# A change to a kernel

A Trainium2 kernel in Tile for eight cores. Each change is traced through the code before it is run; then its result is given, and at the end why.

## The inputs

From the reference program:

~~~python
kernel_name = 'mk_seq_postln_d1_jaxref_r8_a94ffe'
~~~

The reference program's inputs, by name, type and shape, before any split over the cores:

~~~text
L0_attn_x: bfloat16 [16, 256, 128]
L0_attn_in_proj_w: bfloat16 [512, 128]
L0_attn_conv_w: bfloat16 [256, 1, 4]
L0_attn_conv_b: bfloat16 [256]
L0_attn_x_proj_w: bfloat16 [40, 256]
L0_attn_dt_proj_w: bfloat16 [256, 8]
L0_attn_dt_proj_b: bfloat16 [256]
L0_attn_A_log: bfloat16 [256, 16]
L0_attn_D: bfloat16 [256]
L0_attn_out_proj_w: bfloat16 [128, 256]
L0_attn_ln1_g: bfloat16 [128]
L0_attn_ln1_b: bfloat16 [128]
L0_attn_ln2_g: bfloat16 [128]
L0_attn_ln2_b: bfloat16 [128]
L0_attn_ffn_w1: bfloat16 [512, 128]
L0_attn_ffn_b1: bfloat16 [512]
L0_attn_ffn_w2: bfloat16 [128, 512]
L0_attn_ffn_b2: bfloat16 [128]
L0_ffn_Wg: bfloat16 [8, 128, 512]
L0_ffn_Wu: bfloat16 [8, 128, 512]
L0_ffn_Wd: bfloat16 [8, 512, 128]
~~~

## The kernel

This version passes the check below.

~~~python
import contextlib
import concourse.bass as bass
from concourse import mybir
BF = mybir.dt.bfloat16
F32 = mybir.dt.float32
FR = mybir.dt.float32r
AF = mybir.ActivationFunctionType
OP = mybir.AluOpType
ET = mybir.EngineType
MESH = ("core_a", "core_b", "hbm")
def input_shard_spec():
    return {"L0_attn_x": (MESH, None, None)}
def bc(ap, axis, n):
    a = ap.unsqueeze(axis)
    shp = list(a.shape)
    shp[axis] = n
    return a.to_broadcast(shp)
def flat(ap):
    return ap.rearrange("p a b -> p (a b)")
NR = 16
ORDER = """
dD cev0 z0@3 u01 ax0_1@5 crep0_0 ax0_0@4 u00 ax0_2@2 crep0_1 bev0 lx1 utr01@1 e0_0 dg00_0 utr00@6 crep0_2 dg00_2 uev01 e0_1
lt1@0 uev00 ax0_3@7 crep0_3 hev1 e0_2 dbx0@4 dg00_8 dbx2@1 e0_3 scan0 dbx1@6 ax0_5@5 emid0 ax0_4@0 dg01_0 e0_5 ax0_7@2 scan1
in1_0@7 e0_4 dbx5@4 dg01_8 e0_7 ax0_8@5 ax0_6@0 scan2 e0_8 ax0_9@6 dbx3@2 cmul0 e0_6 in1_1 ax0_11@5 vecs2 e0_9 cmul1/1 dbx4@1
scan3 ax0_15@0 e0_11 carry1 carry0 ax0_10@6 carry2 e0_15 cmul2 in1_2 ax0_12@5 e0_10 scan4 in1_3 ax0_14@0 e0_12 carry3 ax0_13@2
cmul3 dbx8@6 e0_14 scan5 ysum0@5 e0_13 dbx6@1 cmul4 ysum1 ldS ysum2 scan6 ysum3 dbx7@0 cmul5 ysum4 sx1 scan7 dbx9@2 sz0 pb1@4
carry6 ldP cmul6 scan8 pd1@1 carry5 dbx10@7 carry4 sp1 scan9 carry7 ysum5 cmul7 dbx13@3 ldE ax1_1@0 ax1_2@6 scan10 ax1_4@1
cmul9 dbx12@2 ysum6 emid1 ysum7 e1_4 u10 cmul8 dbx11@7 y0 e1_1 utr10@1 scan11 o0@5 e1_2 ax1_14@0 cmul10 uev10/1 ysum8@6 e1_14
s1a0 dbx14@1 u11 cev1/1 ysum9 s1g0 cmul11 bev1 scan12 ax1_11@7 crep1_0 ax1_3@0 e1_11 crep1_1 ax1_9@4 ysum10 dg10_0 e1_3 crep1_2
s1e0 ysum11 scan13 ax1_0@7 e1_9 crep1_3 ax1_7@2 dbx15@0 e1_0 cmul12 ax1_8@4 scan14 e1_7 dbx19@3 ax1_5@7 e1_8 ax1_6@2 s1b0
ysum12 e1_5 scan15 cmul14 ax1_13@4 e1_6 dbx16@1 ax1_10@7 e1_13 ax1_15@2 cmul13/1 dg11_8 dbx17@0 e1_10 cmul15/1 ysum13 xh0 e1_15
ysum14 scan16 ysum15 dg10_8 t10@4 f1b0@7 h20 res0 utr11@2 y1 f10 uev11/1 dg11_0 dbx20@4 scan17 ra0 o1@1 ax1_12@2 f20 cmul16
e1_12 s1a1 dbx18@6 s2a0 ldM s1g1 z1@7 s2g0 s1e1 scan18 s1b1 ysum16@0 carry16 cmul17 sz1 xh1 dbx22@2 s2e0 scan19 t11@6 res1
f1b1@7 h21 s2b0 ysum17 f11 cmul18 x20 dbx21@6 ra1 scan20 t20@3 mi0@5 x2T0 f21 carry19 cmul19 g0_0@7 u0_0@3 s2a1 s0_0 scan21
g0_1@4 ysum18 c0_0 carry20 u0_1@7 carry17 carry18 ysum19 s0_1 m0_0/2 s2g1 dbx24@3 cmul20/1 c0_1 dbx23@6 s2e1 scan22 ysum20
g0_2@4 s2b1 u0_2@7 s0_2 d0_0 m0_1/1 cmul21 g0_3@2 c0_2 x21 g0_4@4 scan23 d0_1 s0_3 t21@1 g0_5@7 carry22 s0_4 cmul22 ysum21
u0_5@2 x2T1 scan24 s0_5 dbx25@4 dbx28@6 c0_5 cmul23 u0_4@1 u0_3@7 carry23/1 c0_4 m0_5/1 ysum22 dbx26@2 cmul24/1 c0_3 m0_2/2
ysum23 carry21/1 scan25 g0_6@3 g0_7@1 s0_6 u0_7@7 m0_3/2 d0_2 s0_7 y2 u0_6@3 scan26 dbx27@4 c0_7 o2@0 m0_4/2 d0_3 c0_6 mi1@1
g1_0@7 s1a2 g1_1@3 m0_7/1 s1_0 g1_2@2 m0_6/2 s1g2 scan27 d0_4 s1_1 d0_5 dbx30@7 s1_2 u1_0@3 cmul26 s1e2 d0_6 scan28 c1_0
dbx31@4 u1_1@2 u1_2@3 s1b2 c1_1 cmul27/1 d0_7 dbx29@6 cmul28 cmul25/1 c1_2 ysum24@2 xh2 scan29 ysum25 t12@3 ysum26 m1_0/2 h22
ysum27 ysum28 scan30 f1b2@3 f12 cmul29 d1_0 ra2 res2 g1_3@6 scan31 g1_4@7 s1_3 m1_1/2 f22 ysum29 s1_4 u1_4@3 cmul30/1 u1_3@6
c1_4 cmul31/1 g1_5@4 m1_2/2 u1_5@7 s3a0 c1_3 s2a2 ysum30 s3g0 s2g2 ysum31 s3e0 s1_5 s2e2 m1_3/1 g1_6@3 s3b0 u1_6@6 y3 s1_6 d1_1
s2b2 m1_5 d1_2 c1_6 m1_4/2 d1_3 ob0 o3@4 g1_7@2 x22 u1_7@3 s1a3 s1_7 m1_6/1 t22@7 send0 mi2@6 d1_4 s1g3 x2T2/1 d1_5 s1e3 m1_7
d1_6 s1b3 g2_0@5 u2_0@0 s2_0 xh3 g2_1@2 g2_2@7 c2_0 t13@3 f1b3@5 h23/1 res3 s2_1 d1_7 m2_0/1 f13 s2_2 s3a1 u2_2@0 ra3/1 u2_1@3
g2_3@2 c2_1 m2_2 u2_3@7 f23 s2_3 g2_4@5 m2_1/2 s3g1 s2a3 u2_4@3 c2_3 s3e1 s2g3 d2_0 s2e3 g2_5@0 s2_4 m2_3/1 g2_6@2 s2b3 c2_4
d2_1 g2_7@7 s3b1 x23 s2_6 u2_6@5 m2_4/1 u2_7@3 s2_7 ob1 t23@4 u2_5@2 x2T3/1 c2_7 d2_2 send1 m2_6 d2_3 s2_5 mi3@1 g3_0@7 d2_4
m2_7/2 s3_0 m2_5 g3_1@4 u3_1@3 s3_1 u3_0@5 d2_5 m3_0 d2_6 d2_7 m3_1 g3_2@0 g3_3@7 s3a2 s3_2 u3_2@2 s3g2 g3_4@4 s3e2 s3_3 u3_4@5
m3_2 s3b2 u3_3@3 s3_4 g3_5@0 m3_3 u3_5@7 c3_4 g3_6@2 ob2 s3_5 d3_0 m3_4/2 u3_6@4 s3_6 g3_7@3 m3_5 u3_7@5 s3_7 d3_1 send2 d3_2
c3_7 m3_6 d3_3 d3_4 m3_7/1 d3_5 d3_6 d3_7 s3a3 s3g3 s3e3 s3b3 ob3 send3
"""
def kernel(tc, ins, outs):
    nc = tc.nc
    V, G, S, T, Y = nc.vector, nc.gpsimd, nc.scalar, nc.tensor, nc.sync
    I = {k.replace("L0_attn_", "").replace("L0_ffn_", ""): v for k, v in ins.items()}
    out = outs[0]
    NS, L, D, DI, N = 2, 256, 128, 256, 16
    EPS = 1e-5
    with contextlib.ExitStack() as es:
        cp = es.enter_context(tc.tile_pool(name="const", bufs=1))
        wk = es.enter_context(tc.tile_pool(name="work", bufs=2))
        st = es.enter_context(tc.tile_pool(name="stat", bufs=4))
        dr = es.enter_context(tc.tile_pool(name="dr", bufs=2, space=bass.MemoryType.DRAM))
        ps = es.enter_context(tc.tile_pool(name="ps", bufs=1, space=bass.MemoryType.PSUM))
        def ct(shape, dt, name):
            return cp.tile(shape, dt, name=name)
        bank = {"warm": 0, "pwt": 1, "pwx": 2, "lt0": 3, "pc": 4, "w_t": 2, "wo_t": 4, "in0_0": 5, "pd0": 6, "pb0": 7}
        def pt(name, shape, dt):
            tag = "bank%d" % bank[name]
            return ps.tile(shape, dt, name=tag, tag=tag, bufs=1)
        ms = tc.manual_schedule(engines={ET.PE, ET.Activation, ET.DVE, ET.Pool, ET.SP})
        ms.__enter__()
        x_sb = ct([128, NS, 2, D], BF, "x_sb")
        wn = ct([128, 4, 128], BF, "wn")
        cwr = wk.tile([128, N, L], BF, name="crep")[:].rearrange("p n t -> p (n t)")[:, 0:4 * DI].rearrange("p (o k) -> p o k", k=4)
        alog = ct([128, 2, N], BF, "alog")
        lnv = ct([128, 4], BF, "lnv")
        vec = ct([128, 2], BF, "vec")
        brow = ct([128, 2, 2, 128], BF, "brow")
        G.memset(brow[:], 0.0)
        xpn = ct([40, DI], BF, "xpn")
        dtw = ct([128, 2, 8], BF, "dtw")
        won = ct([128, DI], BF, "won")
        w1n = ct([128, 4, D], BF, "w1n")
        w2n = ct([128, 512], BF, "w2n")
        b1 = ct([128, 128], BF, "b1")
        b2 = ct([128, D], BF, "b2")
        G.memset(b1[:], 0.0)
        G.memset(b2[:], 0.0)
        wg = ct([128, 8, 512], BF, "wg")
        wu = ct([128, 8, 512], BF, "wu")
        wd = ct([128, 8, 512], BF, "wd")
        def colvec(eng, dst, k):
            eng.dma_start(out=dst, in_=I[k][:].unsqueeze(1))
        def colvecs(eng, dst, k):
            eng.dma_start(out=dst, in_=I[k][:].rearrange("(j p) -> p j", p=128))
        S.dma_start(out=wn[:], in_=I["in_proj_w"][:, :].rearrange("(p j) i -> p j i", j=4))
        S.dma_start(out=alog[:], in_=I["A_log"][:, :].rearrange("(j p) n -> p j n", p=128))
        G.dma_start(out=cwr, in_=bc(I["conv_w"][:, :, :].rearrange("c o k -> c (o k)"), 0, 128))
        Y.dma_start(out=x_sb[:, 0], in_=I["x"][0].rearrange("(h p) d -> p h d", h=2))
        Y.dma_start(out=xpn[:], in_=I["x_proj_w"][:, :])
        Y.dma_start(out=dtw[:], in_=I["dt_proj_w"][:, :].rearrange("(j p) r -> p j r", p=128))
        colvec(Y, lnv[:, 0:1], "ln1_g")
        colvec(Y, lnv[:, 1:2], "ln1_b")
        for i, name in enumerate(["conv_b", "dt_proj_b"]):
            Y.dma_start(out=brow[0:2, i], in_=bc(I[name][:].rearrange("(j p) -> j p", p=128), 0, 2))
        Y.dma_start(out=x_sb[:, 1], in_=I["x"][1].rearrange("(h p) d -> p h d", h=2))
        colvecs(Y, vec[:], "D")
        Y.dma_start(out=won[:], in_=I["out_proj_w"][:, :])
        Y.dma_start(out=w1n[:], in_=I["ffn_w1"][:, :].rearrange("(j p) d -> p j d", p=128))
        Y.dma_start(out=w2n[:], in_=I["ffn_w2"][:, :])
        colvec(Y, lnv[:, 2:3], "ln2_g")
        colvec(Y, lnv[:, 3:4], "ln2_b")
        Y.dma_start(out=b1[0:4], in_=I["ffn_b1"][:].rearrange("(f p) -> f p", f=4))
        Y.dma_start(out=b2[0:1], in_=I["ffn_b2"][:].unsqueeze(0))
        warm = ct([128, 512], BF, "warm")
        V.memset(warm[:], 0.0)
        ident = ct([128, 128], BF, "ident")
        G.memset(ident[:], 1.0)
        G.affine_select(out=ident[:], in_=ident[:], pattern=[[-1, 128]], compare_op=OP.is_equal,
                        fill=0.0, base=0, channel_multiplier=1)
        identr = ct([128, 128], FR, "identr")
        V.tensor_copy(out=identr[:], in_=ident[:])
        mhalf = ct([128, 2], F32, "mhalf")
        G.memset(mhalf[:], -0.5)
        zpad = ct([128, NS, 3], F32, "zpad")
        G.memset(zpad[:], 0.0)
        dA = ct([128, NR, 2, 2, 2, 128], F32, "dA")
        diagA = ct([128, 2, N, 128], FR, "diagA")
        sel = ct([128, 4, 128], BF, "sel")
        G.memset(sel[:], 1.0)
        G.affine_select(out=sel[:], in_=sel[:], pattern=[[-1, 4], [0, 128]], compare_op=OP.is_equal, fill=0.0, base=0,
                        channel_multiplier=1)
        G.memset(dA[:].rearrange("p r h n j t -> p (r h n j) t")[:, :, 0], 0.0)
        hT = ct([128, NS, 3 + L], FR, "hT")
        V.tensor_copy(out=hT[:, :, 0:3], in_=zpad[:])
        pw = pt("warm", [128, 512], F32)
        def dummy(k, n):
            for i in range(k):
                T.matmul(out=pw[:, 0:n], lhsT=warm[:, 0:128], rhs=warm[:, 0:n], start=True, stop=True)
        A = ct([128, 2, N], F32, "A")
        S.activation(out=A[:], in_=alog[:], func=AF.Exp)
        def ln_stats(src, nb=2):
            stt = st.tile([128, 2, 6], F32, name="stt")
            mv = st.tile([128, 2, 2], F32, name="mv")
            rs = st.tile([128, 2], F32, name="rs")
            for b in range(nb):
                V.bn_stats(out=stt[:, b], in_=src[:, b])
            for b in range(nb):
                V.bn_aggr(out=mv[:, b], in_=stt[:, b])
            V.tensor_scalar(out=rs[:, 0:nb], in0=mv[:, 0:nb, 1], scalar1=EPS, scalar2=None, op0=OP.add)
            rs2 = st.tile([128, 2], F32, name="rs2")
            G.tensor_tensor(out=rs2[:, 0:nb], in0=rs[:, 0:nb], in1=mhalf[:, 0:nb], op=OP.pow)
            return mv, rs2
        def ln_apply(dst, src, stats, nb=2):
            mv, rs2 = stats
            for b in range(nb):
                V.tensor_scalar(out=dst[:, b], in0=src[:, b], scalar1=mv[:, b, 0:1], scalar2=rs2[:, b:b + 1],
                                op0=OP.subtract, op1=OP.mult)
        wkT = ct([128, 2, 4, 128], FR, "wkT")
        wzT = ct([128, 2, 128], FR, "wzT")
        xpT = ct([128, 2, 40], FR, "xpT")
        dtwT = ct([8, 2, 128], BF, "dtwT")
        cdt = ct([128, 2, 256], FR, "cdt")
        lnf = ct([128, 4], F32, "lnf")
        vecf = ct([128, 2], F32, "vecf")
        diagD = ct([128, 2, 128], FR, "diagD")
        woT = ct([128, 2, 128], BF, "woT")
        w1T = ct([128, 4, 128], BF, "w1T")
        w2T = ct([128, 4, 128], BF, "w2T")
        state = [dict(), dict()]
        def h_norm(s, stats):
            state[s]["xh"] = wk.tile([128, 2, D], FR, name="xh", bufs=1)
            ln_apply(state[s]["xh"], x_sb[:, s], stats)
        def h_tr(s):
            p = pt("lt%d" % s, [128, 2, 128], FR)
            for b in range(2):
                T.transpose(out=p[:, b], in_=state[s]["xh"][:, b], identity=identr[:])
            state[s]["ph"] = p
        def h_evac(s, e="DVE"):
            o = hT[:, s, 3:].rearrange("p (b t) -> p b t", b=2)
            if e == "DVE":
                V.tensor_scalar(out=o, in0=state[s]["ph"][:], scalar1=lnf[:, 0:1], scalar2=lnf[:, 1:2], op0=OP.mult, op1=OP.add)
            else:
                S.activation(out=o, in_=state[s]["ph"][:], func=AF.Identity, scale=lnf[:, 0:1], bias=lnf[:, 1:2])
        def bias_mm(p, i):
            for j in range(2):
                T.matmul(out=p[:, j], lhsT=brow[:, i, j], rhs=flat(sel[:, 0:2]), start=(j == 0), stop=False, skip_group_check=True)
        def inproj(s, js=(0, 1), ks=range(4)):
            if js[0] == 0 and ks[0] == 0:
                state[s]["px"] = pt("in%d_0" % s, [128, 2, L], F32)
                bias_mm(state[s]["px"], 0)
            px = state[s]["px"]
            for j in js:
                for k in ks:
                    T.matmul(out=px[:, j], lhsT=wkT[:, j, k], rhs=hT[:, s, k:k + L], start=False, stop=(k == 3),
                             skip_group_check=True)
        def z_mm(s):
            pz = pt("z%d" % s, [128, 2, L], F32)
            state[s]["pz"] = pz
            for j in range(2):
                T.matmul(out=pz[:, j], lhsT=wzT[:, j], rhs=hT[:, s, 3:3 + L], start=True, stop=True)
        def silu_x(s):
            xc = wk.tile([128, 2, L], FR, name="xc")
            S.activation(out=xc[:], in_=state[s]["px"][:], func=AF.Silu)
            state[s]["xc"] = xc
        def silu_z(s):
            sz = wk.tile([128, 2, L], BF, name="sz")
            S.activation(out=sz[:], in_=state[s]["pz"][:], func=AF.Silu)
            state[s]["sz"] = sz
        def pd_mm(s):
            xc = state[s]["xc"]
            pd = pt("pd%d" % s, [128, 2, L], F32)
            state[s]["pd"] = pd
            bias_mm(pd, 1)
            for ji in range(2):
                for j in range(2):
                    T.matmul(out=pd[:, j], lhsT=cdt[:, ji, j * 128:(j + 1) * 128], rhs=xc[:, ji],
                             start=False, stop=(ji == 1), skip_group_check=True)
        def pb_mm(s):
            xc = state[s]["xc"]
            pb = pt("pb%d" % s, [128, 512], F32)
            state[s]["pb"] = pb
            pbv = pb[:, 0:32].rearrange("p (a n) -> p a n", a=2)
            for blk in range(2):
                for j in range(2):
                    T.matmul(out=pbv[:, blk], lhsT=xc[:, j, blk * 128:(blk + 1) * 128], rhs=xpT[:, j, 8:8 + N],
                             start=(j == 0), stop=(j == 1))
            for j in range(2):
                T.matmul(out=pb[0:N, 128:384], lhsT=xpT[:, j, 24:40], rhs=xc[:, j], start=(j == 0), stop=(j == 1))
        def b_evac(s):
            bt = wk.tile([128, 2, N], BF, name="bt")
            V.tensor_copy(out=bt[:], in_=state[s]["pb"][:, 0:32].rearrange("p (a n) -> p a n", a=2))
            dg = wk.tile([128, 2, N, 128], BF, name="dg")
            state[s].update(bt=bt, dg=dg)
        def c_evac(s, e="DVE"):
            state[s]["cc"] = wk.tile([N, L], BF, name="cc_", bufs=1)
            src = state[s]["pb"][0:N, 128:384]
            if e == "DVE":
                V.tensor_copy(out=state[s]["cc"][:], in_=src)
            else:
                S.copy(out=state[s]["cc"][:], in_=src)
        def c_rep(s, q):
            if q == 0:
                state[s]["cd"] = dr.tile([N, L], BF, name="cd")
                Y.dma_start(out=state[s]["cd"][:], in_=state[s]["cc"][:])
                state[s]["crep"] = wk.tile([128, N, L], BF, name="crep")
            Y.dma_start(out=state[s]["crep"][:, 4 * q:4 * q + 4], in_=bc(state[s]["cd"][4 * q:4 * q + 4, :], 0, 128))
        def diag_b(s, h, lo, hi):
            bt, dg = state[s]["bt"], state[s]["dg"]
            G.affine_select(out=dg[:, h, lo:hi], in_=bc(bt[:, h, lo:hi], 2, 128), pattern=[[0, hi - lo], [-1, 128]],
                            compare_op=OP.is_equal, fill=0.0, base=0, channel_multiplier=1)
        def softplus(s):
            pd = state[s]["pd"]
            dt_ = wk.tile([128, 2, L], FR, name="dt%d" % s, bufs=1)
            S.activation(out=dt_[:], in_=pd[:], func=AF.Softplus)
            state[s]["dt_"] = dt_
        def u_op(s, h):
            if "u" not in state[s]:
                state[s]["u"] = wk.tile([128, 2, L], BF, name="u", bufs=1)
                state[s]["uT"] = wk.tile([128, 2, 2, 128], BF, name="uT")
            t = slice(h * 128, h * 128 + 128)
            V.tensor_tensor(out=state[s]["u"][:, :, t], in0=state[s]["dt_"][:, :, t], in1=state[s]["xc"][:, :, t], op=OP.mult)
        def u_tr(s, h):
            u = state[s]["u"]
            pu = pt("utr%d%d" % (s, h), [128, 2, 128], BF)
            for j in range(2):
                T.transpose(out=pu[:, j], in_=u[:, j, h * 128:(h + 1) * 128], identity=ident[:])
            state[s]["pu", h] = pu
        def u_evac(s, h, e="DVE"):
            (V.tensor_copy if e == "DVE" else S.copy)(out=state[s]["uT"][:, h], in_=state[s]["pu", h][:])
        def diag_a(lo, hi):
            G.affine_select(out=diagA[:, :, lo:hi], in_=bc(A[:, :, lo:hi], 3, 128), pattern=[[0, 2], [0, hi - lo], [-1, 128]],
                            compare_op=OP.is_equal, fill=0.0, base=0, channel_multiplier=1)
        def ax_mm(s, n):
            pe = pt("ax%d_%d" % (s, n), [128, 2, 2, 128], F32)
            for j in range(2):
                T.matmul(out=pe[:, j], lhsT=diagA[:, j, n], rhs=state[s]["dt_"][:, j], start=True, stop=True)
            slot["e", s, n] = pe
        def exp1(s, n, direct=0):
            o = dA[:, (8 * s + n // 2) % NR, :, n % 2]
            if direct:
                for j in range(2):
                    S.activation(out=o[:, :, j, 1:], in_=state[s]["dt_"][:, j].bitcast(F32).rearrange("p (h t) -> p h t", h=2)[:, :, 1:],
                                 func=AF.Exp, scale=A[:, j, n:n + 1])
            else:
                S.activation(out=o[:, :, :, 1:], in_=slot["e", s, n][:].rearrange("p j h t -> p h j t")[:, :, :, 1:], func=AF.Exp)
        a0 = ct([128, 2, N, 2], F32, "a0")
        carry = ct([128, 2, N, 2], FR, "carry")
        def exps_mid(s):
            dt_ = state[s]["dt_"]
            for j in range(2):
                S.activation(out=a0[:, s, :, j], in_=A[:, j], func=AF.Exp, scale=dt_[:, j, 128:129].bitcast(F32))
        slot = {}
        def dbx(g):
            k, q = divmod(g, 8)
            s, h = divmod(k, 2)
            uT, dg = state[s]["uT"], state[s]["dg"]
            pb = pt("dbx%d" % g, [128, 4, 128], F32)
            pbv = pb[:].rearrange("p (n j) t -> p n j t", j=2)
            for j in range(2):
                T.matmul(out=pbv[:, :, j], lhsT=uT[:, h, j], rhs=dg[:, h, 2 * q:2 * q + 2],
                         start=(j == 0), stop=(h == 0), skip_group_check=True)
            if h:
                T.matmul(out=pb[:, :, 0], lhsT=identr[:], rhs=flat(carry[:, s, 2 * q:2 * q + 2]),
                         start=False, stop=True, skip_group_check=True)
            slot["b", g] = pb
        def scan(g):
            k, q = divmod(g, 8)
            s, hf = divmod(k, 2)
            h = wk.tile([128, 4, 128], BF, name="h", bufs=6)
            V.tensor_tensor_scan(out=flat(h[:]), data0=dA[:, (8 * s + q) % NR, hf].rearrange("p n j t -> p (n j t)"), data1=flat(slot["b", g][:]),
                                 initial=0.0, op0=OP.mult, op1=OP.add)
            slot["h", g] = h
        def cmul(g, e):
            k, q = divmod(g, 8)
            s, hf = divmod(k, 2)
            h = slot["h", g]
            hc = wk.tile([128, 4, 128], BF, name="hc", bufs=6)
            c = state[s]["crep"][:, 2 * q:2 * q + 2, hf * 128:(hf + 1) * 128]
            (V if e == "DVE" else G).tensor_tensor(
                out=hc[:].rearrange("p (n j) t -> p n j t", j=2), in0=h[:].rearrange("p (n j) t -> p n j t", j=2),
                in1=bc(c, 2, 2), op=OP.mult)
            slot["c", g] = hc
        def carry_op(g, e):
            k, q = divmod(g, 8)
            s = k // 2
            (V if e == "DVE" else G).tensor_tensor(out=flat(carry[:, s, 2 * q:2 * q + 2]), in0=flat(a0[:, s, 2 * q:2 * q + 2]),
                            in1=slot["h", g][:, :, 127], op=OP.mult)
        U = [dict(s=k // 2, t=slice((k % 2) * 128, (k % 2) * 128 + 128), x=x_sb[:, k // 2, k % 2]) for k in range(4)]
        def ysum(g):
            k, q = divmod(g, 8)
            u = U[k]
            hc = slot["c", g]
            if q == 0:
                u["py"] = pt("ysum%d" % g, [128, 2, 128], F32)
                for j in range(2):
                    T.matmul(out=u["py"][:, j], lhsT=diagD[:, j], rhs=state[u["s"]]["xc"][:, j, u["t"]],
                             start=(j == 0), stop=False, skip_group_check=True)
            py = flat(u["py"][:])
            for nn in range(2):
                T.matmul(out=py, lhsT=ident[:], rhs=flat(hc[:, 2 * nn:2 * nn + 2]), start=False,
                         stop=(q == 7 and nn == 1), skip_group_check=True)
        def post_y(k):
            u = U[k]
            u["y"] = wk.tile([128, 2, 128], BF, name="y")
            V.tensor_tensor(out=u["y"][:], in0=state[u["s"]]["sz"][:, :, u["t"]], in1=u["py"][:], op=OP.mult)
        def post_o(k):
            u = U[k]
            po = pt("o%d" % k, [128, D], F32)
            T.matmul(out=po[:], lhsT=ident[:], rhs=u["x"], start=True, stop=False, skip_group_check=True)
            for j in range(2):
                T.matmul(out=po[:], lhsT=u["y"][:, j], rhs=woT[:, j], start=False, stop=(j == 1), skip_group_check=True)
            u["po"] = po
        def st_a(k, src, rs):
            u = U[k]
            u[rs, "a"] = st.tile([128, 6], F32, name="stt")
            V.bn_stats(out=u[rs, "a"][:], in_=u[src][:])
        def st_g(k, rs):
            u = U[k]
            u[rs, "g"] = st.tile([128, 2], F32, name="mv")
            V.bn_aggr(out=u[rs, "g"][:], in_=u[rs, "a"][:])
        def st_e(k, rs):
            u = U[k]
            u[rs, "e"] = st.tile([128, 1], F32, name="rs")
            V.tensor_scalar(out=u[rs, "e"][:], in0=u[rs, "g"][:, 1:2], scalar1=EPS, scalar2=None, op0=OP.add)
        def st_b(k, rs):
            u = U[k]
            rs2 = st.tile([128, 1], F32, name="rs2")
            G.tensor_tensor(out=rs2[:], in0=u[rs, "e"][:], in1=mhalf[:, 0:1], op=OP.pow)
            u[rs] = (u[rs, "g"], rs2)
        def st_n(k, rs):
            u = U[k]
            mv, rs2 = u[rs]
            u[rs, "n"] = st.tile([128, 1], F32, name="nm")
            V.tensor_scalar(out=u[rs, "n"][:], in0=mv[:, 0:1], scalar1=rs2[:], scalar2=-1.0, op0=OP.mult, op1=OP.mult)
        def norm(dst, src, u, rs, e):
            mv, rs2 = u[rs]
            if e == "ACT":
                S.activation(out=dst[:], in_=src[:], func=AF.Identity, scale=rs2[:], bias=u[rs, "n"][:])
            else:
                V.tensor_scalar(out=dst[:], in0=src[:], scalar1=mv[:, 0:1], scalar2=rs2[:], op0=OP.subtract, op1=OP.mult)
        def post_xh2(k, e):
            u = U[k]
            u["xh2"] = wk.tile([128, D], BF, name="xh2")
            norm(u["xh2"], u["po"], u, "s1", e)
        def post_t1(k):
            u = U[k]
            u["ph2"] = pt("t1%d" % k, [128, 128], BF)
            T.transpose(out=u["ph2"][:], in_=u["xh2"][:], identity=ident[:])
        def post_h2(k, e="ACT"):
            u = U[k]
            u["h2"] = wk.tile([128, 128], BF, name="h2")
            if e == "ACT":
                S.activation(out=u["h2"][:], in_=u["ph2"][:], func=AF.Identity, scale=lnf[:, 2:3], bias=lnf[:, 3:4])
            else:
                V.tensor_scalar(out=u["h2"][:], in0=u["ph2"][:], scalar1=lnf[:, 2:3], scalar2=lnf[:, 3:4], op0=OP.mult, op1=OP.add)
        def post_f1b(k):
            U[k]["pf"] = pt("f1b%d" % k, [128, 4, 128], F32)
            T.matmul(out=U[k]["pf"][:], lhsT=b1[:], rhs=sel[:], start=True, stop=False, skip_group_check=True)
        def post_f1(k):
            u = U[k]
            for f in range(4):
                T.matmul(out=u["pf"][:, f], lhsT=w1T[:, f], rhs=u["h2"][:], start=False, stop=True, skip_group_check=True)
        def post_relu(k, e="ACT"):
            u = U[k]
            u["r"] = wk.tile([128, 4, 128], BF, name="r")
            if e == "ACT":
                S.activation(out=u["r"][:], in_=u["pf"][:], func=AF.Relu)
            else:
                V.tensor_scalar(out=u["r"][:], in0=u["pf"][:], scalar1=0.0, scalar2=None, op0=OP.max)
        def post_res(k):
            u = U[k]
            T.matmul(out=u["po"][:], lhsT=ident[:], rhs=u["x"], start=False, stop=False, skip_group_check=True)
            T.matmul(out=u["po"][:], lhsT=sel[:, 0], rhs=b2[:], start=False, stop=False, skip_group_check=True)
        def post_f2(k):
            u = U[k]
            for f in range(4):
                T.matmul(out=u["po"][:], lhsT=u["r"][:, f], rhs=w2T[:, f], start=False, stop=(f == 3), skip_group_check=True)
        def post_x2(k, e):
            u = U[k]
            u["x2"] = wk.tile([128, D], FR, name="x2")
            norm(u["x2"], u["po"], u, "s2", e)
        def post_t2(k):
            u = U[k]
            u["px2"] = pt("t2%d" % k, [128, 128], FR)
            T.transpose(out=u["px2"][:], in_=u["x2"][:], identity=identr[:])
        def post_x2T(k, e="ACT"):
            u = U[k]
            u["x2T"] = wk.tile([128, 128], BF, name="x2T")
            (S.copy if e == "ACT" else V.tensor_copy)(out=u["x2T"][:], in_=u["px2"][:])
        def moe_init(k):
            u = U[k]
            u["pa"] = pt("mi%d" % k, [128, D], F32)
            T.matmul(out=u["pa"][:], lhsT=identr[:], rhs=u["x2"][:], start=True, stop=False, skip_group_check=True)
        def moe_gu(k, i, which):
            u = U[k]
            w = (wg if which == "g" else wu)[:, i].rearrange("p (f j) -> p j f", j=4)
            p = pt("%s%d_%d" % (which, k, i), [128, 4, 128], F32)
            for q in range(4):
                T.matmul(out=p[:, q], lhsT=w[:, q], rhs=u["x2T"][:], start=True, stop=True)
            u[which, i] = p
        def moe_silu(k, i):
            u = U[k]
            u["sg", i] = wk.tile([128, 4, 128], BF, name="sg", bufs=5)
            S.activation(out=u["sg", i][:], in_=u["g", i][:], func=AF.Silu)
        def moe_copy(k, i):
            u = U[k]
            us = wk.tile([128, 4, 128], BF, name="us", bufs=4)
            S.copy(out=us[:], in_=u["u", i][:])
            u["u", i] = us
        def moe_m(k, i, e):
            u = U[k]
            u["hh", i] = wk.tile([128, 4, 128], BF, name="hh", bufs=6)
            (G if e == "Pool" else V).tensor_tensor(out=u["hh", i][:], in0=u["sg", i][:], in1=u["u", i][:], op=OP.mult)
        def moe_b(k, i):
            u = U[k]
            wdv = wd[:, i].rearrange("p (j h) -> p j h", j=4)
            for q in range(4):
                T.matmul(out=u["pa"][:], lhsT=u["hh", i][:, q], rhs=wdv[:, q], start=False, stop=(i == 7 and q == 3),
                         skip_group_check=True)
        def fin_ob(k, e):
            u = U[k]
            u["ob"] = wk.tile([128, D], BF, name="ob")
            norm(u["ob"], u["pa"], u, "s3", e)
        def fin_send(k):
            dst = flat(diagA[:, 0, 4 * k:4 * k + 4]).bitcast(BF).rearrange("p (r d) -> p r d", r=8)
            with tc.collective(replica_groups=[list(range(8))], shared_outs=[dst], sems=1) as cc:
                (recv,) = cc.sems
                cc.remote_dma_broadcast_einops(dst, U[k]["ob"][:], remote_sem=recv, repeat="R p f -> S p R f")
                cc.wait_inc(recv, 16, acquire=[dst])
            Y.dma_start(out=out[:, :, :].rearrange("(r s) (h p) d -> s h p r d", s=2, h=2)[k // 2, k % 2], in_=dst)
        def table(f):
            S.activation(out=spare[:], in_=mhalf[:, 0:1], func=f)
        spare = ct([128, 1], F32, "spare")
        pws = {}
        def w_tr():
            p = pt("w_t", [128, 2, 4, 128], BF)
            pws["w"] = p
            for j in range(4):
                T.transpose(out=p[:, 0, j], in_=w1n[:, j], identity=ident[:])
                T.transpose(out=p[:, 1, j], in_=w2n[:, j * 128:(j + 1) * 128], identity=ident[:])
        def wo_tr():
            p = pt("wo_t", [128, 2, 128], BF)
            pws["o"] = p
            for j in range(2):
                T.transpose(out=p[:, j], in_=won[:, j * 128:(j + 1) * 128], identity=ident[:])
        def w_ev(i, e):
            (S.copy if e == "ACT" else V.tensor_copy)(out=(w1T, w2T)[i][:], in_=pws["w"][:, i])
        def wo_ev(e):
            (S.copy if e == "ACT" else V.tensor_copy)(out=woT[:], in_=pws["o"][:])
        dummy(5, 512)
        dummy(1, 256)
        pwt = pt("pwt", [128, 4, 128], BF)
        for j in range(4):
            T.transpose(out=pwt[:, j], in_=wn[:, j], identity=ident[:])
        def fold(j):
            V.tensor_tensor(out=wkT[:, j].rearrange("i k (p q) -> i k p q", q=4),
                            in0=bc(pwt[:, :, j * 32:(j + 1) * 32].rearrange("i q p -> i p q"), 1, 4),
                            in1=cwr[:, j * 128:(j + 1) * 128].rearrange("i (p q) k -> i k p q", q=4), op=OP.mult)
        dummy(2, 512)
        p = pt("pwx", [128, 4, 128], BF)
        for j in range(2):
            T.transpose(out=p[0:8, j], in_=dtw[:, j], identity=ident[:])
        for j in range(2):
            T.transpose(out=p[:, 2 + j, 0:40], in_=xpn[:, j * 128:(j + 1) * 128], identity=ident[0:40, 0:40])
        S.copy(out=dtwT[:], in_=p[0:8, 0:2])
        S.copy(out=xpT[:], in_=p[:, 2:4, 0:40])
        table(AF.Silu)
        st0 = ln_stats(x_sb[:, 0])
        h_norm(0, st0)
        h_tr(0)
        V.tensor_scalar(out=A[:], in0=A[:], scalar1=-1.0, scalar2=None, op0=OP.mult)
        V.tensor_copy(out=lnf[:, 0:2], in_=lnv[:, 0:2])
        fold(0)
        h_evac(0)
        fold(1)
        diag_a(0, 4)
        diag_a(4, 8)
        diag_a(8, 12)
        dummy(2, 128)
        pc = pt("pc", [128, 2, 256], F32)
        for j in range(2):
            T.matmul(out=pc[:, j], lhsT=xpn[0:8, j * 128:(j + 1) * 128], rhs=flat(dtwT[:]), start=True, stop=True)
        V.tensor_copy(out=cdt[:], in_=pc[:])
        inproj(0)
        wo_tr()
        w_tr()
        st1 = ln_stats(x_sb[:, 1])
        silu_x(0)
        V.tensor_copy(out=vecf[:], in_=vec[:])
        wo_ev("DVE")
        w_ev(0, "DVE")
        w_ev(1, "DVE")
        V.tensor_copy(out=wzT[:].rearrange("i j (p q) -> i j p q", q=4),
                      in_=pwt[:, :, 64:128].rearrange("i q (j p) -> i j p q", j=2))
        diag_a(12, 16)
        pd_mm(0)
        pb_mm(0)
        softplus(0)
        dummy(1, 512)
        def load_experts(h):
            e = slice(2 * h, 2 * h + 2)
            Y.dma_start(out=wg[:, e], in_=I["Wg"][e].rearrange("e h f -> h e f"))
            Y.dma_start(out=wu[:, e], in_=I["Wu"][e].rearrange("e h f -> h e f"))
            Y.dma_start(out=wd[:, e], in_=I["Wd"][e].rearrange("e (p j) h -> p e (j h)", j=4))
        def diag_d():
            for j in range(2):
                V.tensor_scalar(out=diagD[:, j], in0=ident[:], scalar1=vecf[:, j:j + 1], scalar2=None, op0=OP.mult)
        def vecs2():
            V.tensor_copy(out=lnf[:, 2:4], in_=lnv[:, 2:4])
        DA, AD, PD = ("DVE", "ACT"), ("ACT", "DVE"), ("Pool", "DVE")
        E = {
            "bev0": lambda v: b_evac(0), "bev1": lambda v: b_evac(1), "hev1": lambda v: h_evac(1),
            "cev0": lambda v: c_evac(0), "cev1": lambda v: c_evac(1, DA[v]),
            "z0": lambda v: z_mm(0), "z1": lambda v: z_mm(1), "sx1": lambda v: silu_x(1),
            "sz0": lambda v: silu_z(0), "sz1": lambda v: silu_z(1), "pd1": lambda v: pd_mm(1), "pb1": lambda v: pb_mm(1),
            "sp1": lambda v: softplus(1), "emid0": lambda v: exps_mid(0), "emid1": lambda v: exps_mid(1),
            "ldS": lambda v: table(AF.Silu), "ldP": lambda v: table(AF.Softplus), "ldE": lambda v: table(AF.Exp),
            "ldM": lambda v: table(AF.Silu), "dD": lambda v: diag_d(), "lx1": lambda v: h_norm(1, st1), "lt1": lambda v: h_tr(1),
            "vecs2": lambda v: vecs2(),
        }
        def on(name, f, *a, forms=None):
            E[name] = (lambda v: f(*a, forms[v])) if forms else (lambda v: f(*a))
        for i, (j, ks) in enumerate([((0,), (0, 1)), ((0,), (2, 3)), ((1,), (0, 1)), ((1,), (2, 3))]):
            on("in1_%d" % i, inproj, 1, j, ks)
        for s in range(2):
            for q in range(4):
                on("crep%d_%d" % (s, q), c_rep, s, q)
            for h in range(2):
                on("u%d%d" % (s, h), u_op, s, h)
                on("utr%d%d" % (s, h), u_tr, s, h)
                on("uev%d%d" % (s, h), u_evac, s, h, forms=DA)
                for lo, hi in [(0, 2), (2, 8), (8, 16)] if s == h == 0 else [(0, 8), (8, 16)]:
                    on("dg%d%d_%d" % (s, h, lo), diag_b, s, h, lo, hi)
            for n in range(N):
                on("ax%d_%d" % (s, n), ax_mm, s, n)
                on("e%d_%d" % (s, n), exp1, s, n, forms=(0, 1))
        for g in range(32):
            on("dbx%d" % g, dbx, g)
            on("scan%d" % g, scan, g)
            on("carry%d" % g, carry_op, g, forms=PD)
            on("cmul%d" % g, cmul, g, forms=PD)
            on("ysum%d" % g, ysum, g)
        for k in range(4):
            for name, f in [("y", post_y), ("o", post_o), ("t1", post_t1), ("f1b", post_f1b), ("f1", post_f1),
                            ("res", post_res), ("f2", post_f2), ("t2", post_t2), ("mi", moe_init),
                            ("send", fin_send)]:
                on("%s%d" % (name, k), f, k)
            for name, f, rs in [("xh", post_xh2, "s1"), ("x2", post_x2, "s2"), ("ob", fin_ob, "s3")]:
                on("%s%d" % (name, k), f, k, forms=DA)
                on("%sn%d" % (rs, k), st_n, k, rs)
            for name, f in [("h2", post_h2), ("ra", post_relu), ("x2T", post_x2T)]:
                on("%s%d" % (name, k), f, k, forms=AD)
            for rs, src in [("s1", "po"), ("s2", "po"), ("s3", "pa")]:
                on("%sa%d" % (rs, k), st_a, k, src, rs)
                on("%sg%d" % (rs, k), st_g, k, rs)
                on("%se%d" % (rs, k), st_e, k, rs)
                on("%sb%d" % (rs, k), st_b, k, rs)
            for i in range(8):
                kk = "%d_%d" % (k, i)
                on("g" + kk, moe_gu, k, i, "g")
                on("u" + kk, moe_gu, k, i, "u")
                on("s" + kk, moe_silu, k, i)
                on("c" + kk, moe_copy, k, i)
                on("m" + kk, moe_m, k, i, forms=("DVE", "DVE", "Pool"))
                on("d" + kk, moe_b, k, i)
        tasks = []
        for w in ORDER.split():
            w, _, b = w.partition("@")
            name, _, v = w.partition("/")
            tasks.append((name, int(v or 0)))
            if b:
                bank[name] = int(b)
        for name, v in tasks:
            E[name](v)
            if name == "crep0_3":
                load_experts(0)
                load_experts(1)
            if name == "crep1_3":
                load_experts(2)
                load_experts(3)
        ms.__exit__(None, None, None)
~~~

## The check

Each version is built for the chip and then run in the instruction-level simulator with its race detector on. The run must end, and the outputs must be finite and agree with the reference within bounds. A version can fail by a data race, a semaphore race, a deadlock, NaN or inf, wrong values, a read of memory that it has not written, or a refusal by the build. The simulator fills memory that was never written with NaN and refuses most reads of bytes that still belong to an earlier tile. Tile gives a tile its slot at its first write; tiles of one tag take their slots in the order in which the code first writes them, while other ready work may be reordered; a deadlock over slots is found when the kernel is built. The race detector takes semaphore waits and drains, with what follows from them, as order. Queue order serves between TensorE's matmuls and transposes, except in the row-tile case below; on another engine it does not order a compute instruction's write after an earlier compute instruction's read, whatever the distance. It also counts as data races, when nothing orders them, two engines on one PSUM bank and 32-partition quadrant, reads included; two matmuls from different row tiles of one tiling mode into one bank and quadrant; and two Pool instructions in which different Q7 cores both read or both write the same 16 partitions, the cores being counted from each operand's start partition. A wait on an engine's compute instruction covers its earlier compute instructions. Most reads of SBUF or PSUM bytes last written under another tensor's name are refused, padding included.

## Change 1, to the kernel above

~~~diff
--- before.py
+++ after.py
@@ -19,34 +19,34 @@
     return ap.rearrange("p a b -> p (a b)")
 NR = 16
 ORDER = """
-dD cev0 z0@3 u01 ax0_1@5 crep0_0 ax0_0@4 u00 ax0_2@2 crep0_1 bev0 lx1 utr01@1 e0_0 dg00_0 utr00@6 crep0_2 dg00_2 uev01 e0_1
-lt1@0 uev00 ax0_3@7 crep0_3 hev1 e0_2 dbx0@4 dg00_8 dbx2@1 e0_3 scan0 dbx1@6 ax0_5@5 emid0 ax0_4@0 dg01_0 e0_5 ax0_7@2 scan1
-in1_0@7 e0_4 dbx5@4 dg01_8 e0_7 ax0_8@5 ax0_6@0 scan2 e0_8 ax0_9@6 dbx3@2 cmul0 e0_6 in1_1 ax0_11@5 vecs2 e0_9 cmul1/1 dbx4@1
-scan3 ax0_15@0 e0_11 carry1 carry0 ax0_10@6 carry2 e0_15 cmul2 in1_2 ax0_12@5 e0_10 scan4 in1_3 ax0_14@0 e0_12 carry3 ax0_13@2
-cmul3 dbx8@6 e0_14 scan5 ysum0@5 e0_13 dbx6@1 cmul4 ysum1 ldS ysum2 scan6 ysum3 dbx7@0 cmul5 ysum4 sx1 scan7 dbx9@2 sz0 pb1@4
-carry6 ldP cmul6 scan8 pd1@1 carry5 dbx10@7 carry4 sp1 scan9 carry7 ysum5 cmul7 dbx13@3 ldE ax1_1@0 ax1_2@6 scan10 ax1_4@1
-cmul9 dbx12@2 ysum6 emid1 ysum7 e1_4 u10 cmul8 dbx11@7 y0 e1_1 utr10@1 scan11 o0@5 e1_2 ax1_14@0 cmul10 uev10/1 ysum8@6 e1_14
-s1a0 dbx14@1 u11 cev1/1 ysum9 s1g0 cmul11 bev1 scan12 ax1_11@7 crep1_0 ax1_3@0 e1_11 crep1_1 ax1_9@4 ysum10 dg10_0 e1_3 crep1_2
-s1e0 ysum11 scan13 ax1_0@7 e1_9 crep1_3 ax1_7@2 dbx15@0 e1_0 cmul12 ax1_8@4 scan14 e1_7 dbx19@3 ax1_5@7 e1_8 ax1_6@2 s1b0
-ysum12 e1_5 scan15 cmul14 ax1_13@4 e1_6 dbx16@1 ax1_10@7 e1_13 ax1_15@2 cmul13/1 dg11_8 dbx17@0 e1_10 cmul15/1 ysum13 xh0 e1_15
-ysum14 scan16 ysum15 dg10_8 t10@4 f1b0@7 h20 res0 utr11@2 y1 f10 uev11/1 dg11_0 dbx20@4 scan17 ra0 o1@1 ax1_12@2 f20 cmul16
-e1_12 s1a1 dbx18@6 s2a0 ldM s1g1 z1@7 s2g0 s1e1 scan18 s1b1 ysum16@0 carry16 cmul17 sz1 xh1 dbx22@2 s2e0 scan19 t11@6 res1
-f1b1@7 h21 s2b0 ysum17 f11 cmul18 x20 dbx21@6 ra1 scan20 t20@3 mi0@5 x2T0 f21 carry19 cmul19 g0_0@7 u0_0@3 s2a1 s0_0 scan21
-g0_1@4 ysum18 c0_0 carry20 u0_1@7 carry17 carry18 ysum19 s0_1 m0_0/2 s2g1 dbx24@3 cmul20/1 c0_1 dbx23@6 s2e1 scan22 ysum20
-g0_2@4 s2b1 u0_2@7 s0_2 d0_0 m0_1/1 cmul21 g0_3@2 c0_2 x21 g0_4@4 scan23 d0_1 s0_3 t21@1 g0_5@7 carry22 s0_4 cmul22 ysum21
-u0_5@2 x2T1 scan24 s0_5 dbx25@4 dbx28@6 c0_5 cmul23 u0_4@1 u0_3@7 carry23/1 c0_4 m0_5/1 ysum22 dbx26@2 cmul24/1 c0_3 m0_2/2
-ysum23 carry21/1 scan25 g0_6@3 g0_7@1 s0_6 u0_7@7 m0_3/2 d0_2 s0_7 y2 u0_6@3 scan26 dbx27@4 c0_7 o2@0 m0_4/2 d0_3 c0_6 mi1@1
-g1_0@7 s1a2 g1_1@3 m0_7/1 s1_0 g1_2@2 m0_6/2 s1g2 scan27 d0_4 s1_1 d0_5 dbx30@7 s1_2 u1_0@3 cmul26 s1e2 d0_6 scan28 c1_0
-dbx31@4 u1_1@2 u1_2@3 s1b2 c1_1 cmul27/1 d0_7 dbx29@6 cmul28 cmul25/1 c1_2 ysum24@2 xh2 scan29 ysum25 t12@3 ysum26 m1_0/2 h22
-ysum27 ysum28 scan30 f1b2@3 f12 cmul29 d1_0 ra2 res2 g1_3@6 scan31 g1_4@7 s1_3 m1_1/2 f22 ysum29 s1_4 u1_4@3 cmul30/1 u1_3@6
-c1_4 cmul31/1 g1_5@4 m1_2/2 u1_5@7 s3a0 c1_3 s2a2 ysum30 s3g0 s2g2 ysum31 s3e0 s1_5 s2e2 m1_3/1 g1_6@3 s3b0 u1_6@6 y3 s1_6 d1_1
-s2b2 m1_5 d1_2 c1_6 m1_4/2 d1_3 ob0 o3@4 g1_7@2 x22 u1_7@3 s1a3 s1_7 m1_6/1 t22@7 send0 mi2@6 d1_4 s1g3 x2T2/1 d1_5 s1e3 m1_7
-d1_6 s1b3 g2_0@5 u2_0@0 s2_0 xh3 g2_1@2 g2_2@7 c2_0 t13@3 f1b3@5 h23/1 res3 s2_1 d1_7 m2_0/1 f13 s2_2 s3a1 u2_2@0 ra3/1 u2_1@3
-g2_3@2 c2_1 m2_2 u2_3@7 f23 s2_3 g2_4@5 m2_1/2 s3g1 s2a3 u2_4@3 c2_3 s3e1 s2g3 d2_0 s2e3 g2_5@0 s2_4 m2_3/1 g2_6@2 s2b3 c2_4
-d2_1 g2_7@7 s3b1 x23 s2_6 u2_6@5 m2_4/1 u2_7@3 s2_7 ob1 t23@4 u2_5@2 x2T3/1 c2_7 d2_2 send1 m2_6 d2_3 s2_5 mi3@1 g3_0@7 d2_4
-m2_7/2 s3_0 m2_5 g3_1@4 u3_1@3 s3_1 u3_0@5 d2_5 m3_0 d2_6 d2_7 m3_1 g3_2@0 g3_3@7 s3a2 s3_2 u3_2@2 s3g2 g3_4@4 s3e2 s3_3 u3_4@5
-m3_2 s3b2 u3_3@3 s3_4 g3_5@0 m3_3 u3_5@7 c3_4 g3_6@2 ob2 s3_5 d3_0 m3_4/2 u3_6@4 s3_6 g3_7@3 m3_5 u3_7@5 s3_7 d3_1 send2 d3_2
-c3_7 m3_6 d3_3 d3_4 m3_7/1 d3_5 d3_6 d3_7 s3a3 s3g3 s3e3 s3b3 ob3 send3
+lx1 ax0_1@3 u00 ax0_0@5 u01 ax0_2@4 cev0 utr00@2 utr01@1 bev0 lt1@6 e0_0 uev00 crep0_0 z0@0 dg00_0 uev01 hev1 e0_1 dg00_2
+crep0_1 dbx0@7 ax0_3@2 dD e0_2 crep0_2 ax0_4@1 scan0 dg01_0 dbx1@5 e0_3 crep0_3 ax0_9@6 e0_4 dbx3@3 ax0_5@4 dg00_8 scan1 emid0
+in1_0@2 e0_5 ax0_7@7 e0_9 dbx2@1 dg01_8 carry0/1 ax0_6@4 vecs2 e0_7 scan2 dbx4@5 ax0_14@6 e0_6 in1_1 carry1 ax0_8@7 e0_14 scan3
+cmul1 ax0_15@4 dbx5@1 e0_8 ax0_10@6 e0_15 in1_2 carry2 in1_3 scan4 e0_10 cmul2 dbx6@7 ax0_12@3 e0_11/1 ax0_13@4 carry3/1
+cmul0/1 dbx7@6 cmul3 e0_13 scan5 ysum0@5 e0_12 ysum1 ysum2 cmul4 ldS ysum3 scan6 dbx8@4 carry5 ysum4 cmul5 sx1 scan7 dbx10@3
+sz0 pd1@1 ldP cmul6 scan8 dbx9@7 ysum5 pb1@2 carry7 carry4 scan9 sp1 cmul7 dbx11@0 ldE ax1_9@6 ax1_0@4 scan10 cmul8 ysum6
+dbx13@1 ax1_11@7 e1_12/1 ysum7 u10 cmul9 dbx12@3 y0 e1_0 scan11 utr10@5 e1_15/1 o0@4 carry6 cmul10 e1_6/1 scan12 ax1_1@0 cmul11
+e1_1 s1a0 e1_11 dbx14@3 scan13 ax1_13@0 uev10/1 cmul12 ax1_7@7 cev1/1 ysum8@5 e1_13 crep1_0 s1g0 bev1 ysum9 s1e0 e1_7 scan14
+ysum10 s1b0 crep1_1 ysum11 e1_2/1 dbx15@1 crep1_2 dg10_0 ax1_14@2 s1n0 crep1_3 scan15 ysum12 emid1 ax1_3@0 xh0/1 cmul13 dbx17@7
+e1_14 dbx16@3 cmul14/1 res0 f1b0@1 e1_3 scan16 t10@2 cmul15 ysum13 e1_9 ysum14 ax1_5@0 e1_8/1 ax1_10@6 h20/1 dg10_8 ysum15
+carry16/1 u11 e1_10 f10 y1 dbx19@3 ra0 scan17 ax1_4@2 cmul16 o1@6 e1_5 dbx18@5 f20 e1_4 utr11@1 s1a1 z1@0 cmul17 s2a0 ldM
+ysum16@7 s1g1 s2g0 s1e1 carry17/1 dbx20@2 s2e0 scan18 s1b1 ysum17 sz1 s2b0 s1n1 scan19 uev11/1 dbx21@5 cmul18 xh1/1 t11@0
+f1b1@1 s2n0 h21 scan20 res1 dbx22@3 cmul19 x20/1 f11 ysum18 ra1 mi0@0 t20@4 scan21 dbx23@2 carry18 x2T0 cmul20 ysum19 g0_0@1
+g0_1@4 scan22 s0_0 f21 cmul21 g0_2@5 s0_1 ysum20 u0_2@1 s0_2 scan23 u0_0@4 cmul22 g0_3@3 c0_2 u0_3@5 s0_3 ysum21 s2a1 u0_1@1
+cmul23/1 c0_0 dg11_0 g0_4@2 s2g1 ysum22 carry22/1 c0_1 s2e1 ysum23 m0_0/1 u0_4@3 carry20/1 s2b1 y2 s0_4 d0_0 m0_2/1 dbx24@4
+m0_1/2 c0_4 dbx26@1 s2n1 carry23/1 scan24 dbx25@7 c0_3 o2@2 x21/1 g0_5@3 m0_4/2 u0_5@5 s0_5 m0_3/1 t21@6 d0_1 scan25 g0_6@4
+x2T1 u0_6@3 cmul24 s0_6 g0_7@6 d0_2 c0_6 m0_5 d0_3 u0_7@4 s0_7 cmul25 d0_4 s1a2 m0_6/1 d0_5 c0_7 mi1@7 s1g2 g1_0@3 carry21/1
+s1e2 carry19/1 d0_6 scan26 m0_7/2 s1_0 dbx27@5 g1_1@6 u1_1@4 s1_1 u1_0@3 scan27 dg11_8 d0_7 c1_1 g1_2@1 ysum24@6 c1_0 s1b2
+cmul26/1 ysum25 s1_2 m1_1/1 dbx28@4 m1_0/2 s1n2 ysum26 s3a0 xh2/1 scan28 dbx30@5 dbx29@3 cmul27 t12@1 d1_0 h22 d1_1 scan29 res2
+f1b2@4 f12 cmul28 ysum27 ra2 dbx31@1 scan30 u1_2@3 g1_3@4 cmul29 c1_2 ysum28 f22 scan31 s1_3 u1_3@5 g1_4@3 m1_2/2 c1_3 ysum29
+g1_5@4 s2a2 s1_4 u1_5@1 cmul30/1 u1_4@5 s2g2 s1_5 m1_3/2 cmul31/1 ysum30 s2e2 d1_2 m1_4 c1_5 ysum31 g1_6@3 s2b2 m1_5/1 u1_6@4
+y3 s1_6 g1_7@1 x22 u1_7@5 c1_6 o3@6 s3g0 mi2@3 s3e0 t22@2 s1_7 d1_3 s1a3 s3b0 x2T2/1 d1_4 s1g3 m1_6/1 d1_5 g2_0@4 s1e3 m1_7
+u2_0@2 s1b3 s2_0 d1_6 s3n0 g2_1@1 xh3 c2_0 u2_1@5 t13@4 res3 s2_1 d1_7 m2_0/1 f1b3@2 ob0/1 h23/1 g2_2@1 s3a1 c2_1 f13 send0
+s3g1 u2_2@4 s3e1 s2_2 ra3/1 g2_3@0 g2_4@5 c2_2 s3b1 m2_1/1 u2_4@1 s2_3 f23 ob1 m2_2/2 u2_3@2 c2_4 s2a3 d2_0 s2g3 d2_1 s2_4 s2e3
+g2_5@4 s2b3 g2_6@7 c2_3 m2_4/1 d2_2 send1 u2_6@0 s2_5 x23 g2_7@1 m2_3/1 c2_6 u2_7@5 mi3@2 t23@6 d2_3 c2_7 x2T3/1 d2_4 s2_6
+u2_5@4 g3_0@0 m2_5 s2_7 u3_0@6 g3_1@5 m2_6/1 s3_0 u3_1@7 m2_7/1 d2_5 s3_1 m3_0 d2_6 d2_7 c3_1 g3_2@4 s3a2 g3_3@1 m3_1/1 s3_2
+u3_3@0 s3g2 u3_2@5 s3e2 s3_3 g3_4@6 m3_2 s3b2 g3_5@7 c3_3 u3_5@4 ob2 u3_4@1 s3_5 m3_3/1 g3_6@5 send2 s3_4 d3_0 m3_5 g3_7@0 s3_6
+d3_1 m3_4 u3_6@3 s3_7 u3_7@7 m3_6 d3_2 d3_3 d3_4 m3_7 d3_5 d3_6 d3_7 s3a3 s3g3 s3e3 s3b3 ob3 send3
 """
 def kernel(tc, ins, outs):
     nc = tc.nc
@@ -83,6 +83,7 @@
         w1n = ct([128, 4, D], BF, "w1n")
         w2n = ct([128, 512], BF, "w2n")
         b1 = ct([128, 128], BF, "b1")
+        b1c = ct([128, 4], BF, "b1c")
         b2 = ct([128, D], BF, "b2")
         G.memset(b1[:], 0.0)
         G.memset(b2[:], 0.0)
@@ -111,8 +112,9 @@
         colvec(Y, lnv[:, 2:3], "ln2_g")
         colvec(Y, lnv[:, 3:4], "ln2_b")
         Y.dma_start(out=b1[0:4], in_=I["ffn_b1"][:].rearrange("(f p) -> f p", f=4))
+        colvecs(Y, b1c[:], "ffn_b1")
         Y.dma_start(out=b2[0:1], in_=I["ffn_b2"][:].unsqueeze(0))
-        warm = ct([128, 512], BF, "warm")
+        warm = ct([128, 128], BF, "warm")
         V.memset(warm[:], 0.0)
         ident = ct([128, 128], BF, "ident")
         G.memset(ident[:], 1.0)
@@ -136,7 +138,7 @@
         pw = pt("warm", [128, 512], F32)
         def dummy(k, n):
             for i in range(k):
-                T.matmul(out=pw[:, 0:n], lhsT=warm[:, 0:128], rhs=warm[:, 0:n], start=True, stop=True)
+                T.matmul(out=pw[:, 0:n].rearrange("p (a b) -> p a b", b=128), lhsT=warm[:], rhs=bc(warm[:], 1, n // 128), start=True, stop=True)
         A = ct([128, 2, N], F32, "A")
         S.activation(out=A[:], in_=alog[:], func=AF.Exp)
         def ln_stats(src, nb=2):
@@ -394,17 +396,24 @@
                 S.activation(out=u["h2"][:], in_=u["ph2"][:], func=AF.Identity, scale=lnf[:, 2:3], bias=lnf[:, 3:4])
             else:
                 V.tensor_scalar(out=u["h2"][:], in0=u["ph2"][:], scalar1=lnf[:, 2:3], scalar2=lnf[:, 3:4], op0=OP.mult, op1=OP.add)
-        def post_f1b(k):
-            U[k]["pf"] = pt("f1b%d" % k, [128, 4, 128], F32)
-            T.matmul(out=U[k]["pf"][:], lhsT=b1[:], rhs=sel[:], start=True, stop=False, skip_group_check=True)
+        def post_f1b(k, bias):
+            u = U[k]
+            u["pf"] = pt("f1b%d" % k, [128, 4, 128], F32)
+            u["bias"] = bias
+            if bias:
+                T.matmul(out=u["pf"][:], lhsT=b1[:], rhs=sel[:], start=True, stop=False, skip_group_check=True)
         def post_f1(k):
             u = U[k]
             for f in range(4):
-                T.matmul(out=u["pf"][:, f], lhsT=w1T[:, f], rhs=u["h2"][:], start=False, stop=True, skip_group_check=True)
-        def post_relu(k, e="ACT"):
+                T.matmul(out=u["pf"][:, f], lhsT=w1T[:, f], rhs=u["h2"][:], start=(f == 0 and not u["bias"]), stop=True,
+                         skip_group_check=True)
+        def post_relu(k, e):
             u = U[k]
             u["r"] = wk.tile([128, 4, 128], BF, name="r")
-            if e == "ACT":
+            if not u["bias"]:
+                for f in range(4):
+                    S.activation(out=u["r"][:, f], in_=u["pf"][:, f], func=AF.Relu, bias=b1c[:, f:f + 1])
+            elif e == "ACT":
                 S.activation(out=u["r"][:], in_=u["pf"][:], func=AF.Relu)
             else:
                 V.tensor_scalar(out=u["r"][:], in0=u["pf"][:], scalar1=0.0, scalar2=None, op0=OP.max)
@@ -582,15 +591,17 @@
             on("cmul%d" % g, cmul, g, forms=PD)
             on("ysum%d" % g, ysum, g)
         for k in range(4):
-            for name, f in [("y", post_y), ("o", post_o), ("t1", post_t1), ("f1b", post_f1b), ("f1", post_f1),
+            for name, f in [("y", post_y), ("o", post_o), ("t1", post_t1), ("f1", post_f1),
                             ("res", post_res), ("f2", post_f2), ("t2", post_t2), ("mi", moe_init),
                             ("send", fin_send)]:
                 on("%s%d" % (name, k), f, k)
             for name, f, rs in [("xh", post_xh2, "s1"), ("x2", post_x2, "s2"), ("ob", fin_ob, "s3")]:
                 on("%s%d" % (name, k), f, k, forms=DA)
                 on("%sn%d" % (rs, k), st_n, k, rs)
-            for name, f in [("h2", post_h2), ("ra", post_relu), ("x2T", post_x2T)]:
+            for name, f in [("h2", post_h2), ("x2T", post_x2T)]:
                 on("%s%d" % (name, k), f, k, forms=AD)
+            on("f1b%d" % k, post_f1b, k, forms=(True, True, False))
+            on("ra%d" % k, post_relu, k, forms=("ACT", "DVE", "ACT"))
             for rs, src in [("s1", "po"), ("s2", "po"), ("s3", "pa")]:
                 on("%sa%d" % (rs, k), st_a, k, src, rs)
                 on("%sg%d" % (rs, k), st_g, k, rs)
~~~

### Trace

1. Hunks in order.
   - `ORDER` is rewritten. It changes the issue order on PE, ACT, DVE and Pool, the bank suffixes and the form digits, and it adds `s1n*`/`s2n*`/`s3n*`.
   - `b1c` [128,4] BF is added, with a DMA through `colvecs` from `ffn_b1`.
   - `warm` shrinks to [128,128], and `dummy` uses a broadcast rhs.
   - `post_f1b`, `post_f1` and `post_relu` gain an unbiased form.
   - Registration of `f1b` and `ra` moves to new `forms` tuples.

2. Is the `dummy` operand legal? For n=512, `pw[:, 0:512]` becomes [128,4,128] and the rhs is `bc(warm[:], 1, 4)`, also [128,4,128] with step 0 on the middle dim. For n=256 the counts are 2 and 2; for 128 they are 1 and 1. The output stays in one 2 KiB bank. `V.memset(warm[:], 0.0)` writes all 128 columns first. This closes.

3. `b1c`: `ffn_b1` has 512 elements, and `(j p) -> p j` with p=128 gives [128,4], so every byte is written by the DMA. It is read only when `u["bias"]` is false, which needs `f1b*/2`. `ORDER` has `f1b0@1`, `f1b1@1`, `f1b2@4` and `f1b3@2`, all form 0, so bias is True and the first matmul has `start=True`. The four `start=False` matmuls then accumulate, as the Trainium skill's PSUM page describes for bits set by the first matmul. `ra0` to `ra2` use ACT and `ra3/1` uses DVE. The values are unchanged.

4. Do ACT norms read an `n` that exists? `xh0/1` follows `s1n0`, `xh1/1` follows `s1n1`, `xh2/1` follows `s1n2`, `x20/1` follows `s2n0`, `x21/1` follows `s2n1`, and `ob0/1` follows `s3n0`. Each `st_n` follows its `st_b`. The name order holds.

5. Exponentials: the slot is `(8*s + n//2) % 16`, 0–7 for s=0 and 8–15 for s=1, so no slot is reused. First trip: `scan0` follows `e0_0` and `e0_1`. Middle: `scan5` follows `e0_10` and `e0_11/1`. Last: `scan23` follows `e1_14` and `e1_15/1`. Direct forms such as `e0_11/1` need no `ax`; they read `dt_` and the already negated `A`.

6. Diagonals: `dbx0` follows `dg00_0`. `dbx3` and `dbx2` follow `dg00_2`, and `dbx4` follows `dg00_8`. `dbx24` follows `dg11_0`, and `dbx28` (n 8,9 of half 1) follows `dg11_8`. All closed.

7. Pool forms of `moe_m` need an SBUF operand, because GpSimd has no PSUM port. `m0_1/2`, `m0_4/2`, `m0_7/2`, `m1_0/2`, `m1_2/2`, `m1_3/2` and `m2_2/2` are each preceded by the matching `c`, which replaces `u["u", i]` with an SBUF tile. Legal.

8. Long-held banks. `mi0@0` is held until `ob0/1`; the next bank 0 user is `g2_3@0`, after it. `o1@6` is held until `x21/1`; the next is `t21@6`. `o0@4` is held until `x20/1`; the next is `t20@4`. `mi1@7` is held until `ob1`; the next is `g2_6@7`. No cycle appears in these.

9. Rings in `wk`. For `hc` with 6 buffers, `cmul25` needs the tile of `cmul19`, and `ysum19` stands well before it. `cmul30` needs tile 24, and `ysum24` precedes. For `sg` with 5, `s0_5` needs `s0_0` released by `m0_0/1`, which precedes. For `hh` with 6, the seventh write `m0_6/1` needs tile m0_0, read by `d0_0` earlier. Closed.

10. Ring `h`: `wk.tile([128, 4, 128], BF, name="h", bufs=6)`. Scans stand in order 0 to 31, so `scan(g)` takes the slot of `scan(g-6)`, which is freed only after `cmul(g-6)` and, for half 0, `carry_op(g-6)`, since that reads `slot["h", g][:, :, 127]`.
    - First: `scan6` needs `cmul0/1` and `carry0/1`; both precede.
    - Middle: `scan10` needs `carry4`, which stands before `scan9`. `scan12` needs `carry6`; the text is `o0@4 carry6 cmul10 e1_6/1 scan12`, so it precedes narrowly.
    - `scan22` needs `carry16/1`, `scan23` needs `carry17/1`, and `scan24` needs `carry18`: all precede.

11. Does `scan25` find the slot of `scan19` free? Live h tiles are 19, 20, 21, 22, 23 and 24: six tiles in six buffers. The line is `t21@6 d0_1 scan25 g0_6@4`. The only `carry19` is later: `g1_0@3 carry21/1`, then `s1e2 carry19/1 d0_6 scan26`. So the last reader of tile 19 is issued after the writer that needs its slot.

12. Which engines are these? `PD = ("Pool", "DVE")`, so `/1` puts `carry19` on DVE, and `scan25` is also on DVE as `V.tensor_tensor_scan`. The block runs under `tc.manual_schedule(engines={ET.PE, ET.Activation, ET.DVE, ET.Pool, ET.SP})`, whose purpose with a hand-written `ORDER` is to fix the order on each engine. `scan25` waits for the release of tile 19, while that release waits for `carry19`, which sits behind `scan25` in the same queue. The Trainium skill says the VectorE queue is strict FIFO, so the chip would not pass `carry19` ahead either.

13. Could the scheduler hoist `carry19` instead? Its inputs, `a0` from `emid1` and h tile 19, are ready long before. Only a free reordering on DVE would save it, and DVE is among the manually ordered engines. In the passing order `carry19` stood before `scan21`, well inside the six-slot window.

14. Remaining neighbours: `scan26` needs `carry20/1`, which precedes; `scan27` needs `carry21/1`, which precedes; `scan28` and `scan29` need `carry22/1` and `carry23/1`, which precede. `dbx27` needs `carry19`, which precedes it. Only the pair `scan25`/`carry19` is inverted.

15. Weighing: the operand changes close, and the new bias path is unused. The inverted pair forms a slot cycle on one engine, independent of timing, which slot assignment at build should meet before any simulation. The forecast is a deadlock over the `h` slots; the remaining doubt is whether manual order on DVE is strict.

Verdict before the run: it deadlocks (chance of passing: 7 in 100).

### Result

The version passed the check.

## Why change 1 passed

A near version was refused by the build:

~~~text
ValueError: Not enough space for pool "stat" with 0.75 kb per partition, max_allocated=0 in MemoryType.SB. There was 0.65625 kb per partition left
Pool allocated at kernel.py:76
~~~

From that version to this one:

~~~diff
--- before.py
+++ after.py
@@ -115,5 +115,5 @@
         colvecs(Y, b1c[:], "ffn_b1")
         Y.dma_start(out=b2[0:1], in_=I["ffn_b2"][:].unsqueeze(0))
-        warm = ct([128, 512], BF, "warm")
+        warm = ct([128, 128], BF, "warm")
         V.memset(warm[:], 0.0)
         ident = ct([128, 128], BF, "ident")
@@ -139,5 +139,5 @@
         def dummy(k, n):
             for i in range(k):
-                T.matmul(out=pw[:, 0:n], lhsT=warm[:, 0:128], rhs=warm[:, 0:n], start=True, stop=True)
+                T.matmul(out=pw[:, 0:n].rearrange("p (a b) -> p a b", b=128), lhsT=warm[:], rhs=bc(warm[:], 1, n // 128), start=True, stop=True)
         A = ct([128, 2, N], F32, "A")
         S.activation(out=A[:], in_=alog[:], func=AF.Exp)
~~~

The tightest place is SBUF space, and the line that keeps it is `warm = ct([128, 128], BF, "warm")`.

The new `ORDER` calls `s1n0`, `s1n1`, `s1n2`, `s2n0`, `s2n1` and `s3n0`, which the old one never did. `st_n` therefore adds a tag, `nm`, to the `stat` pool. Padded to 32 B, the tags `stt` (48 B, so 64), `mv`, `rs`, `rs2` and `nm` take 64 + 4 × 32 = 192 B. With `bufs=4` that is 768 B, the message's 0.75 kb. Without `nm` the pool needs 640 B, which would have fitted the 0.65625 kb (672 B) left.

The near version was 96 B short. It differs only in `warm` and `dummy`. Shrinking `warm` from 512 to 128 BF columns frees 1024 − 256 = 768 B, so about 1440 B stands against 768. `dummy` then feeds the one 128-column block through `bc(warm[:], 1, n // 128)`, with counts 4, 2 and 1, so the matmul widths stay.

The deciding rule is per-partition pool space. It comes from the message and the padding rule.

The slot order of `h` also holds. A tile takes any free slot, and at `scan25` only tiles 19, 21 and 24 are still unreleased, so the new tile makes four of six.

On a chip. No chip run of this version is shown, and a pass in the simulator leaves that open.

The trace in hindsight. Step 11 went wrong: "Live h tiles are 19, 20, 21, 22, 23 and 24". It assumed fixed rotation, with `scan25` needing the slot of `scan19`. Slots come from a free pool, and a tile gives its slot back when its own last reader is done.

In the printed order `cmul20`, `carry20/1`, `cmul22`, `carry22/1`, `cmul23/1` and `carry23/1` all stand before `scan25`, so tiles 20, 22 and 23 are free. A late `carry19/1` merely keeps one slot longer. Steps 12 to 15 inherit the error: the order on DVE may be strict and there is still no cycle. Step 10's "takes the slot of `scan(g-6)`" is the same false rule. Its pairs are in order anyway. Step 9 uses the same false pairing for `hc`, `sg` and `hh` ("`cmul25` needs the tile of `cmul19`"); its conclusion stands because the readers it names come early enough.

No step visited space. Step 4 noted the `s1n` to `s3n` tasks but not that `name="nm"` is a new tag with four buffers. Step 2 proved the new `dummy` legal without asking what the smaller `warm` pays for. The padded sum of the `stat` tags could be formed from the code.

To carry over. When a reordered schedule first calls a helper that allocates a tile of a new tag, add its padded tag times `bufs` to the pool. When a late reader seems to block a ring, count the tiles still unreleased instead of pairing tile g with tile g minus `bufs`.
